# Attention stage: ordering between TensorE and ScalarE on the PSUM tile `at_pT`, shared by the transposes and the third remainder bank

A Trainium2 kernel in raw Bass, reviewed for correctness before it was run.

## The reference

~~~python
import numpy as np
import jax
import jax.numpy as jnp
def _softmax(x, axis=-1):
    return jax.nn.softmax(x, axis=axis)
def _gelu(x):
    return jax.nn.gelu(x, approximate=True)
def _silu(x):
    return jax.nn.silu(x)
def _sigmoid(x):
    return jax.nn.sigmoid(x)
def _layernorm(x, axis=-1, eps=1e-05):
    m = jnp.mean(x, axis=axis, keepdims=True)
    v = jnp.var(x, axis=axis, keepdims=True)
    return (x - m) / jnp.sqrt(v + eps)
def _scatter_add(tgt, idx, src, axis=0):
    return tgt.at[idx].add(src)
def _segment_sum(src, seg, n):
    return jax.ops.segment_sum(src, seg, n)
kernel_name = 'mk_early_fusion_embed_d1_tok_img768_r4_2223f8'
def setup_inputs(seed: int=0):
    np.random.seed(seed)
    _w = jnp.asarray
    def _rec_inputs():
        import jax
        import jax.numpy as jnp
        _rk = jax.random.key(seed)
        x = -0.000222058 + 0.999998 * jax.random.normal(jax.random.fold_in(_rk, 1), (32, 3, 84, 84), jnp.float32)
        x_txt = jax.random.randint(jax.random.fold_in(_rk, 51), (32, 128), 0, 12563, jnp.int32)
        return (x, x_txt)
    x, x_txt = _rec_inputs()
    def _L0_tok_setup():
        import jax, jax.numpy as jnp
        import numpy as np
        from jax import lax
        HIDDEN = 192
        C_IN = 3
        PATCH = 16
        SIDE = 32
        NUM_PATCHES = SIDE * SIDE
        def _position_ids(nb_h, nb_w):
            boundaries = np.arange(1.0 / SIDE, 1.0, 1.0 / SIDE, dtype=np.float32)
            frac_h = np.arange(0.0, 1.0 - 1e-06, 1.0 / nb_h, dtype=np.float32)
            frac_w = np.arange(0.0, 1.0 - 1e-06, 1.0 / nb_w, dtype=np.float32)
            bh = np.searchsorted(boundaries, frac_h, side='right')
            bw = np.searchsorted(boundaries, frac_w, side='right')
            return jnp.asarray((bh[:, None] * SIDE + bw).reshape(-1), dtype=jnp.int32)
        key = jax.random.key(seed)
        k1, k2, k3 = jax.random.split(key, 3)
        pixel_values = jax.random.normal(k1, (32, C_IN, 128, 128), dtype=jnp.float32)
        conv_w = jax.random.normal(k2, (HIDDEN, C_IN, PATCH, PATCH), dtype=jnp.float32) * 0.02
        conv_b = jnp.zeros((HIDDEN,), dtype=jnp.float32)
        pos_table = jax.random.normal(k3, (NUM_PATCHES, HIDDEN), dtype=jnp.float32) * 0.02
        return {'pixel_values': pixel_values, 'conv_w': conv_w, 'conv_b': conv_b, 'pos_table': pos_table}
    _L0_tok_all = _L0_tok_setup()
    _L0_tok_in = {k: v for k, v in _L0_tok_all.items() if k in ('conv_w', 'conv_b', 'pos_table')}
    del _L0_tok_all
    def _L0_txt_setup():
        import jax, jax.numpy as jnp
        import numpy as np
        VOCAB, N_TURNS, OUT_DIM, POLY_DEG, MAX_POS = (50257, 8, 192, 4, 512)
        B, S = (16, 512)
        LN_EPS = 1e-12
        key = jax.random.key(seed)
        k1, k2, k3, k4 = jax.random.split(key, 4)
        turns = jax.random.randint(k1, (VOCAB, N_TURNS), -10, 11).astype(jnp.float32)
        poly_coeffs = jax.random.normal(k2, (N_TURNS, POLY_DEG + 1, OUT_DIM), dtype=jnp.float32) * 0.02
        pos_table = jax.random.normal(k3, (MAX_POS, OUT_DIM), dtype=jnp.float32) * 0.02
        ln_gamma = jnp.ones((OUT_DIM,), dtype=jnp.float32)
        ln_beta = jnp.zeros((OUT_DIM,), dtype=jnp.float32)
        input_ids = jax.random.randint(k4, (B, S), 0, VOCAB)
        return {'turns': turns, 'poly_coeffs': poly_coeffs, 'pos_table': pos_table, 'ln_gamma': ln_gamma, 'ln_beta': ln_beta, 'input_ids': input_ids}
    _L0_txt_all = _L0_txt_setup()
    _L0_txt_in = {k: v for k, v in _L0_txt_all.items() if k in ('turns', 'poly_coeffs', 'pos_table', 'ln_gamma', 'ln_beta')}
    del _L0_txt_all
    def _L0_attn_setup():
        import jax, jax.numpy as jnp
        import numpy as np
        ALPHA = 0.35
        BITS_A = 8
        BITS_W = 8
        BITS_S = 4
        NUM_HEADS = 12
        def round_ln(x):
            y = jnp.floor(jnp.log2(x))
            up = x - 2.0 ** y > 2.0 ** (y + 1.0) - x
            return y + up.astype(x.dtype)
        def fq_act(x, bits=BITS_A):
            xmin = x.min()
            xmax = x.max()
            scale = jnp.maximum((xmax - xmin) / (2.0 ** bits - 1.0), 1e-08)
            zp = jnp.round(-xmin / scale)
            q = jnp.clip(jnp.round(x / scale) + zp, 0.0, 2.0 ** bits - 1.0)
            return ((q - zp) * scale, scale)
        def fq_weight(w, bits=BITS_W):
            wmax = jnp.maximum(jnp.abs(w).max(axis=1, keepdims=True), 1e-08)
            scale = wmax / (2.0 ** (bits - 1) - 1.0)
            q = jnp.clip(jnp.round(w / scale), -2.0 ** (bits - 1), 2.0 ** (bits - 1) - 1.0)
            return q * scale
        def _int_polynomial(x_int, sf):
            c0, c1, c2 = (0.35815147, 0.96963238, 1.0)
            b_int = jnp.floor(c1 / c0 / sf)
            c_int = jnp.floor(c2 / c0 / (sf * sf))
            z = x_int * (x_int + b_int) + c_int
            return (z, c0 * sf * sf)
        def _int_exp(x_int, sf):
            ln2 = -0.6931
            n = 30.0
            x0_int = jnp.floor(ln2 / sf)
            x_int = jnp.maximum(x_int, n * x0_int)
            qf = jnp.floor(x_int / x0_int)
            r = x_int - x0_int * qf
            exp_int, exp_sf = _int_polynomial(r, sf)
            exp_int = jnp.maximum(jnp.floor(exp_int * 2.0 ** (n - qf)), 0.0)
            return (exp_int, exp_sf / 2.0 ** n)
        def log_int_softmax(x, sf, bits=BITS_S):
            x_int = x / sf
            x_int = x_int - x_int.max(axis=-1, keepdims=True)
            exp_int, _ = _int_exp(x_int, sf)
            exp_sum = exp_int.sum(axis=-1, keepdims=True)
            BIG = 2.0 ** 31
            ratio = jnp.where(exp_int > 0.0, exp_sum / jnp.maximum(exp_int, 1.0), BIG)
            softmax_out = jnp.round(ratio)
            rounds = round_ln(jnp.maximum(softmax_out, 1.0))
            mask = rounds >= 2.0 ** bits
            qlog = jnp.clip(rounds, 0.0, 2.0 ** bits - 1.0)
            return jnp.where(mask, 0.0, 2.0 ** (-qlog))
        key = jax.random.key(seed)
        ks = jax.random.split(key, 5)
        B, N, C = (64, 197, 192)
        return {'x': jax.random.normal(ks[0], (B, N, C), jnp.float32), 'qkv_w': jax.random.normal(ks[1], (3 * C, C), jnp.float32) * 0.02, 'qkv_b': jax.random.normal(ks[2], (3 * C,), jnp.float32) * 0.02, 'proj_w': jax.random.normal(ks[3], (C, C), jnp.float32) * 0.02, 'proj_b': jax.random.normal(ks[4], (C,), jnp.float32) * 0.02}
    _L0_attn_all = _L0_attn_setup()
    _L0_attn_in = {k: v for k, v in _L0_attn_all.items() if k in ('qkv_w', 'qkv_b', 'proj_w', 'proj_b')}
    del _L0_attn_all
    def _L0_ffn_setup():
        import jax, jax.numpy as jnp
        import numpy as np
        B, T, H, F, E = (128, 32, 192, 768, 3)
        key = jax.random.key(seed)
        ks = jax.random.split(key, 4)
        s = 0.02
        return {'x': jax.random.normal(ks[0], (B, T, H), jnp.float32), 'Wg': jax.random.normal(ks[1], (E, H), jnp.float32) * s, 'W1': jax.random.normal(ks[2], (E, H, F), jnp.float32) * s, 'b1': jnp.zeros((E, F), jnp.float32), 'W2': jax.random.normal(ks[3], (E, F, H), jnp.float32) * s, 'b2': jnp.zeros((E, H), jnp.float32)}
    _L0_ffn_all = _L0_ffn_setup()
    _L0_ffn_in = {k: v for k, v in _L0_ffn_all.items() if k in ('Wg', 'W1', 'b1', 'W2', 'b2')}
    del _L0_ffn_all
    return {'x': x, 'x_txt': x_txt, 'L0_tok_conv_w': _L0_tok_in['conv_w'], 'L0_tok_conv_b': _L0_tok_in['conv_b'], 'L0_tok_pos_table': _L0_tok_in['pos_table'], 'L0_txt_turns': _L0_txt_in['turns'], 'L0_txt_poly_coeffs': _L0_txt_in['poly_coeffs'], 'L0_txt_pos_table': _L0_txt_in['pos_table'], 'L0_txt_ln_gamma': _L0_txt_in['ln_gamma'], 'L0_txt_ln_beta': _L0_txt_in['ln_beta'], 'L0_attn_qkv_w': _L0_attn_in['qkv_w'], 'L0_attn_qkv_b': _L0_attn_in['qkv_b'], 'L0_attn_proj_w': _L0_attn_in['proj_w'], 'L0_attn_proj_b': _L0_attn_in['proj_b'], 'L0_ffn_Wg': _L0_ffn_in['Wg'], 'L0_ffn_W1': _L0_ffn_in['W1'], 'L0_ffn_b1': _L0_ffn_in['b1'], 'L0_ffn_W2': _L0_ffn_in['W2'], 'L0_ffn_b2': _L0_ffn_in['b2']}
def reference(x, x_txt, L0_tok_conv_w, L0_tok_conv_b, L0_tok_pos_table, L0_txt_turns, L0_txt_poly_coeffs, L0_txt_pos_table, L0_txt_ln_gamma, L0_txt_ln_beta, L0_attn_qkv_w, L0_attn_qkv_b, L0_attn_proj_w, L0_attn_proj_b, L0_ffn_Wg, L0_ffn_W1, L0_ffn_b1, L0_ffn_W2, L0_ffn_b2):
    import jax
    import jax.numpy as jnp
    def _L0_tok_ref(pixel_values, conv_w, conv_b, pos_table):
        import jax, jax.numpy as jnp
        import numpy as np
        from jax import lax
        HIDDEN = 192
        C_IN = 3
        PATCH = 16
        SIDE = 32
        NUM_PATCHES = SIDE * SIDE
        def _position_ids(nb_h, nb_w):
            boundaries = np.arange(1.0 / SIDE, 1.0, 1.0 / SIDE, dtype=np.float32)
            frac_h = np.arange(0.0, 1.0 - 1e-06, 1.0 / nb_h, dtype=np.float32)
            frac_w = np.arange(0.0, 1.0 - 1e-06, 1.0 / nb_w, dtype=np.float32)
            bh = np.searchsorted(boundaries, frac_h, side='right')
            bw = np.searchsorted(boundaries, frac_w, side='right')
            return jnp.asarray((bh[:, None] * SIDE + bw).reshape(-1), dtype=jnp.int32)
        B, _, H, W = pixel_values.shape
        nb_h, nb_w = (H // PATCH, W // PATCH)
        patches = lax.conv_general_dilated(pixel_values, conv_w, window_strides=(PATCH, PATCH), padding='VALID', dimension_numbers=('NCHW', 'OIHW', 'NCHW'))
        patches = patches + conv_b[None, :, None, None]
        embeddings = patches.reshape(B, HIDDEN, nb_h * nb_w).transpose(0, 2, 1)
        pos_ids = _position_ids(nb_h, nb_w)
        pos_emb = pos_table[pos_ids]
        return embeddings + pos_emb[None, :, :]
    def _L0_txt_ref(turns, poly_coeffs, pos_table, ln_gamma, ln_beta, input_ids):
        import jax, jax.numpy as jnp
        import numpy as np
        VOCAB, N_TURNS, OUT_DIM, POLY_DEG, MAX_POS = (50257, 8, 192, 4, 512)
        B, S = (16, 512)
        LN_EPS = 1e-12
        b, s = input_ids.shape
        x = turns[input_ids]
        powers = x[..., None] ** jnp.arange(POLY_DEG + 1, dtype=x.dtype)
        emb = jnp.einsum('bstp,tpd->bsd', powers, poly_coeffs)
        emb = emb + pos_table[:s][None, :, :]
        mu = jnp.mean(emb, axis=-1, keepdims=True)
        var = jnp.mean(jnp.square(emb - mu), axis=-1, keepdims=True)
        out = (emb - mu) * jax.lax.rsqrt(var + LN_EPS) * ln_gamma + ln_beta
        return out
    def _L0_attn_ref(x, qkv_w, qkv_b, proj_w, proj_b):
        import jax, jax.numpy as jnp
        import numpy as np
        ALPHA = 0.35
        BITS_A = 8
        BITS_W = 8
        BITS_S = 4
        NUM_HEADS = 12
        def round_ln(x):
            y = jnp.floor(jnp.log2(x))
            up = x - 2.0 ** y > 2.0 ** (y + 1.0) - x
            return y + up.astype(x.dtype)
        def fq_act(x, bits=BITS_A):
            xmin = x.min()
            xmax = x.max()
            scale = jnp.maximum((xmax - xmin) / (2.0 ** bits - 1.0), 1e-08)
            zp = jnp.round(-xmin / scale)
            q = jnp.clip(jnp.round(x / scale) + zp, 0.0, 2.0 ** bits - 1.0)
            return ((q - zp) * scale, scale)
        def fq_weight(w, bits=BITS_W):
            wmax = jnp.maximum(jnp.abs(w).max(axis=1, keepdims=True), 1e-08)
            scale = wmax / (2.0 ** (bits - 1) - 1.0)
            q = jnp.clip(jnp.round(w / scale), -2.0 ** (bits - 1), 2.0 ** (bits - 1) - 1.0)
            return q * scale
        def _int_polynomial(x_int, sf):
            c0, c1, c2 = (0.35815147, 0.96963238, 1.0)
            b_int = jnp.floor(c1 / c0 / sf)
            c_int = jnp.floor(c2 / c0 / (sf * sf))
            z = x_int * (x_int + b_int) + c_int
            return (z, c0 * sf * sf)
        def _int_exp(x_int, sf):
            ln2 = -0.6931
            n = 30.0
            x0_int = jnp.floor(ln2 / sf)
            x_int = jnp.maximum(x_int, n * x0_int)
            qf = jnp.floor(x_int / x0_int)
            r = x_int - x0_int * qf
            exp_int, exp_sf = _int_polynomial(r, sf)
            exp_int = jnp.maximum(jnp.floor(exp_int * 2.0 ** (n - qf)), 0.0)
            return (exp_int, exp_sf / 2.0 ** n)
        def log_int_softmax(x, sf, bits=BITS_S):
            x_int = x / sf
            x_int = x_int - x_int.max(axis=-1, keepdims=True)
            exp_int, _ = _int_exp(x_int, sf)
            exp_sum = exp_int.sum(axis=-1, keepdims=True)
            BIG = 2.0 ** 31
            ratio = jnp.where(exp_int > 0.0, exp_sum / jnp.maximum(exp_int, 1.0), BIG)
            softmax_out = jnp.round(ratio)
            rounds = round_ln(jnp.maximum(softmax_out, 1.0))
            mask = rounds >= 2.0 ** bits
            qlog = jnp.clip(rounds, 0.0, 2.0 ** bits - 1.0)
            return jnp.where(mask, 0.0, 2.0 ** (-qlog))
        B, N, C = x.shape
        H = NUM_HEADS
        hd = C // H
        attn_scale = hd ** (-0.5)
        gmax = jnp.maximum(jnp.abs(x).max(axis=(0, 1)), 1e-08)
        wmax = jnp.maximum(jnp.abs(qkv_w).max(axis=0), 1e-08)
        cs = gmax ** ALPHA / wmax ** (1.0 - ALPHA)
        cs = 2.0 ** round_ln(cs)
        x_s = x / cs[None, None, :]
        w_s = qkv_w * cs[None, :]
        xq, _ = fq_act(x_s)
        wq = fq_weight(w_s)
        h = jnp.einsum('bnc,mc->bnm', xq, wq) + qkv_b
        h, _ = fq_act(h)
        qkv = h.reshape(B, N, 3, H, hd).transpose(2, 0, 3, 1, 4)
        q, k, v = (qkv[0], qkv[1], qkv[2])
        attn = jnp.einsum('bhnd,bhmd->bhnm', q, k) * attn_scale
        attn, a_scale = fq_act(attn)
        attn = log_int_softmax(attn, a_scale)
        out = jnp.einsum('bhnm,bhmd->bhnd', attn, v)
        out = out.transpose(0, 2, 1, 3).reshape(B, N, C)
        out, _ = fq_act(out)
        pw = fq_weight(proj_w)
        out = jnp.einsum('bnc,mc->bnm', out, pw) + proj_b
        out, _ = fq_act(out)
        return out
    def _L0_ffn_ref(x, Wg, W1, b1, W2, b2):
        import jax, jax.numpy as jnp
        import numpy as np
        B, T, H, F, E = (128, 32, 192, 768, 3)
        scores = jax.nn.softmax(jnp.mean(x, axis=1) @ Wg.T, axis=-1)
        _, idx = jax.lax.top_k(scores, 1)
        sel = idx[:, 0]
        h = jax.nn.gelu(jnp.einsum('bth,ehf->betf', x, W1) + b1[None, :, None, :], approximate=False)
        y = jnp.einsum('betf,efh->beth', h, W2) + b2[None, :, None, :]
        w = scores * jax.nn.one_hot(sel, E, dtype=scores.dtype)
        out = jnp.einsum('beth,be->bth', y, w)
        return out
    h = _L0_tok_ref(x, L0_tok_conv_w, L0_tok_conv_b, L0_tok_pos_table)
    h = jnp.concatenate([h, _L0_txt_ref(L0_txt_turns, L0_txt_poly_coeffs, L0_txt_pos_table, L0_txt_ln_gamma, L0_txt_ln_beta, x_txt)], axis=1)
    h = h + _L0_attn_ref(_layernorm(h, axis=-1), L0_attn_qkv_w, L0_attn_qkv_b, L0_attn_proj_w, L0_attn_proj_b)
    h = h + _L0_ffn_ref(_layernorm(h, axis=-1), L0_ffn_Wg, L0_ffn_W1, L0_ffn_b1, L0_ffn_W2, L0_ffn_b2)
    return h
_drawn_inputs = setup_inputs
def setup_inputs(seed=0):
    import zlib
    import numpy as np
    out = dict(_drawn_inputs(seed))
    spreads = {'L0_tok_conv_b': (0.0, 0.1),
     'L0_txt_ln_gamma': (1.0, 0.2),
     'L0_txt_ln_beta': (0.0, 0.1),
     'L0_ffn_b1': (0.0, 0.666),
     'L0_ffn_b2': (0.0, 0.1)}
    factors = {'L0_tok_pos_table': 6.754,
     'L0_txt_pos_table': 200.0,
     'L0_attn_qkv_b': 8.0,
     'L0_attn_proj_b': 2.85,
     'L0_ffn_Wg': 200.0}
    for name, (base, spread) in spreads.items():
        noise = np.random.default_rng([zlib.crc32(name.encode()), seed]).standard_normal(out[name].shape)
        drawn = base * np.exp(spread * noise) if base else spread * noise
        out[name] = jnp.asarray(drawn.astype(out[name].dtype))
    for name, factor in factors.items():
        out[name] = (out[name] * factor).astype(out[name].dtype)
    return out
~~~

## The kernel before

This version failed with a data race:

~~~text
PsumBankConflict: PSUM bank conflict (core 0): PE WRITE(at_pT) and the earlier Activation READ(at_pT) both use PSUM bank 5, partitions 0-31, and nothing orders them: the earlier instruction is Activation instruction #408 and engine PE is only synchronized with Activation instructions through #405. Two engines may not access one 2048-byte PSUM bank within the same 32-partition quadrant at the same time, reads included and whether or not their bytes overlap (here partitions 0-127 on Activation and 0-127 on PE): the bank is one single-ported RAM per partition and the hardware does not arbitrate. On trn2 the NEFF runs to completion and NRT reports TRAINIUM_NC_ERROR_TYPE_PSUM_COLLISION (NRT_EXEC_COMPLETED_WITH_ERR, code 1004), a colliding read can return corrupted data and a colliding Activation or DVE write is mostly dropped; measured for every pairing of a PE write, an Activation read or write and a DVE read or write in one block, clean across quadrants and across banks. Order the two with a semaphore wait, or put them on different banks. (neuron-cc's scheduler fences such pairs, in a pass concourse does not run; Tile serializes the accesses to each PSUM bank.)
Prior Instruction I-5047 : ACT Activation out=[dt.bfloat16@pT_all_set+1836:[[2316, 128], [1, 384]]] in=[dt.int16@at_pT_set+384:[[2048, 128], [1, 384]], 8384.5, 1, 0] func=ActivationFunctionType.Copy  update:S[at_ev_done]++1
[cut]
~~~

Parts that the change does not touch are left out, as marked.

~~~python
from contextlib import ExitStack
import numpy as np
import concourse.bass as bass
from concourse import mybir
ALU = mybir.AluOpType
ACT = mybir.ActivationFunctionType
F32 = mybir.dt.float32
BF16 = mybir.dt.bfloat16
F16 = mybir.dt.float16
I16 = mybir.dt.int16
U8, U16 = mybir.dt.uint8, mybir.dt.uint16
I32 = mybir.dt.int32
AX = mybir.AxisListType.X
RMAX = bass.bass_isa.ReduceOp.max
P = 128
B, NI, NT = 32, 25, 128
N = NI + NT
T = B * N
IW = N - 32
ID = 32 - NI
C = 192
CK = (128, 64)
G = B // 4
NTILE = B + G
H, HD = 12, 16
HT = H // 4
RT = H + HT
E, FF = 3, 768
KI = 6
FT = FF // P
BIG = 3.0e38
LEVELS = 255.0
ROUND = 12582912.0
EXPONENT = -8388608
LN2 = float(np.log(2.0))
V_UNIT = 2.0 ** 40
P_UNIT = 2.0 ** 111 / V_UNIT
PARTS = 3
WORD = 1024
NUDGE = 2.0 ** -13
SHARE = float(np.float32(4.0 / 9.0 * (1.0 + 2.0 ** -23)))
LOWER = 2.0 ** -64
RANKS = 255.5 * 128 + 0.5 - 128.0 * (254 - 64)
LAST, FIRST = 241.0 * 128, 16.0 * 128
def ds(start, size):
    return bass.ds(start, size)
class Ctx:
# ... lines 48 to 51 left out
    def sb(self, name, shape, dt=F32, stack=None):
        return (stack or self.stack).enter_context(self.nc.sbuf_tensor(name, shape, dt))
    def ps(self, name, shape, dt=F32, stack=None):
        return (stack or self.stack).enter_context(self.nc.psum_tensor(name, shape, dt))
    def sem(self, name):
        return self.stack.enter_context(self.nc.semaphore(name))
def embed(k, m):
    nc, d = k.nc, k.d
    Hres, xnT, ident = m["H"], m["xnT"], m["ident"]
    PIECES = 4
    HALVES = 3
    EARLY = 3
# ... lines 64 to 426 left out
def range_h(k, m):
    nc = k.nc
    xqT, wqT, wdT = m["xqT"], m["wqT"], m["wdT"]
    TILES, NCH, W, SLOTS, LAG = 5, 6, T // 12, 4, 2
    UNITS = NCH * TILES
# ... lines 432 to 511 left out
def quant_qkv(k, m):
    nc, d = k.nc, k.d
    xqT, xqI, wqT, qk, vt, vi = (m[x] for x in ("xqT", "xqI", "wqT", "qk", "vt", "vi"))
    NCH, W = B // 2, 2 * N
# ... lines 516 to 650 left out
def range_scores(k, m):
    W, RING, SLOTS = N // 2 + 1, 4, 4
    with ExitStack() as st:
# ... lines 654 to 666 left out
        CLEARED = 4
# ... lines 668 to 679 left out
        with k.nc.Block() as block:
# ... lines 681 to 740 left out
            def _(pe):
# ... lines 742 to 754 left out
                        pe.wait_ge(negated, n + 1)
                        pe.wait_ge(turned, n + 1)
                    if not (isinstance(n, int) and 3 * n + b < SLOTS):
                        pe.wait_ge(seen, n * 3 + b + 1 - SLOTS)
                    for i, (out, (q, minus, keys)) in enumerate(zip(parts(banks[:, slot(u, b), 1, :]), operands(n, u, b))):
                        pe.matmul(out, q, keys(first), start=(i == 0), stop=False, skip_group_check=True)
                        mm = pe.matmul(out, minus, keys(second), start=False, stop=True, skip_group_check=True)
                    mm.then_inc(parted, 1)
                def extremes(n, u, b):
                    pe.wait_ge(split, n * 3 + b + 1)
                    low, high = (parts(banks[:, slot(u, b), i, :]) for i in range(2))
                    for lo, hi, (q, minus, keys) in zip(low, high, operands(n, u, b)):
                        pe.matmul(lo, minus, keys(first), start=False, stop=True, skip_group_check=True)
                        mm = pe.matmul(hi, q, keys(second), start=False, stop=True, skip_group_check=True)
                    mm.then_inc(summed, 1)
                def body(n, u):
                    for b in range(3):
                        differences(n, u, b)
                        if b == 2:
                            extremes(n, u, 0)
                        elif not early(n, 1):
                            extremes(n - 1, (u - 1) % RING, b + 1)
                rows(pe, body)
                for b in (1, 2):
                    extremes(B - 1, (B - 1) % RING, b)
            @block.vector
            def _(v):
                link = chained(k, v)
                v.memset(zero[:, :], 0.0).then_inc(cleared, 1)
                v.memset(kbflat[:, :].bitcast(F32), 0.0).then_inc(cleared, 1)
                v.memset(m["kbflat"][:, :].bitcast(F32), 0.0).then_inc(own_ok, 1)
                v.tensor_tensor(own[:, :], ident[:, 0:RT], ident[:, RT:2 * RT], ALU.add).then_inc(own_ok, 1)
                v.wait_ge(own_ok, 2)
                v.tensor_tensor(own[:, :], own[:, :], ident[:, 2 * RT:3 * RT], ALU.add).then_inc(own_ok, 1)
                v.memset(vbd[:, :, :, :, :], 0.0).then_inc(own_ok, 1)
                def body(n, u):
                    for b in range(3):
                        v.wait_ge(summed, n * 3 + b + 1)
                        v.tensor_reduce(ends[:, :, n, 5 * b:5 * b + 5], banks[:, slot(u, b), :, 0:5 * W].rearrange("p i (t n) -> p i t n", n=W), AX, ALU.max).then_inc(seen, 1)
                rows(v, body)
                v.wait_ge(seen, 3 * B)
                rmax = ends[:, 1, :, :]
                flat = lambda x: x.rearrange("p b t -> p (b t)")
                link(v.tensor_reduce(mm1[:, 0:1], flat(rmax), AX, ALU.max))
                link(v.tensor_reduce(mm1[:, 1:2], flat(ends[:, 0, :, :]), AX, ALU.max))
                qh, qa = m["qh"], m["qa"]
                link(v.tensor_tensor(con[:, 0:1], qh[:, 0:1], qh[:, 0:1], ALU.mult))
                link(v.tensor_scalar(con[:, 0:1], con[:, 0:1], HD ** -0.5, None, ALU.mult))
                v.tensor_scalar(mm1[:, :], mm1[:, :], con[:, 0:1], None, ALU.mult).then_inc(sr, 1)
                v.wait_ge(sred, 3)
                quant_params(v, link, mm2, qa)
                inv = qa[:, 1:2]
                c = lambda i: con[:, i:i + 1]
                whole = flat(ends[:, 0, :, :])
                v.tensor_scalar(c(0), c(0), inv, None, ALU.mult)
                link(v.tensor_scalar(c(1), inv, 0.6931, 0.5, ALU.mult, ALU.add))
                v.tensor_scalar(flat(rmax), flat(rmax), c(0), None, ALU.mult)
                v.tensor_scalar(c(9), qa[:, 3:4], NUDGE, None, ALU.add)
                link(v.tensor_scalar(c(1), c(1), ROUND, ROUND, ALU.add, ALU.subtract))
                v.tensor_scalar(whole, flat(rmax), ROUND, ROUND, ALU.add, ALU.subtract)
                v.tensor_scalar(c(0), c(0), -1.0, None, ALU.mult)
                link(v.tensor_scalar(c(1), c(1), 256.0, None, ALU.min))
                v.reciprocal(c(4), c(0))
                link(v.tensor_scalar(c(8), c(1), -30.0, LEVELS, ALU.mult, ALU.add))
                v.scalar_tensor_tensor(flat(rmax), flat(rmax), NUDGE - 0.5, whole, ALU.add, ALU.max)
                link(v.tensor_scalar(c(8), c(8), 0.0, None, ALU.max))
                link(v.tensor_scalar(flat(rmax), flat(rmax), c(9), c(8), ALU.min, ALU.add))
                link(v.tensor_scalar(flat(rmax), flat(rmax), c(4), None, ALU.mult))
                part = lambda i: m["tops"][:, :, i, :]
                for i in range(PARTS):
                    link(v.tensor_copy(part(i), rmax))
                    if i < PARTS - 1:
                        link(v.tensor_tensor(rmax, rmax, part(i), ALU.subtract))
def attention(k, m):
    NB = RT // 3
    HALF = 8
    CHUNK = 8
    GROUPS = 3
    ROOM = (-1, 0, -2, 1, 2)
    with ExitStack() as st:
        sb = lambda n, s, t=F32: k.sb(n, s, t, st)
        s = m["at_stage"]
        vt, vbd, con, identb = (m[x] for x in ("vt", "vbd", "con", "identb"))
        pick, tops, line = m["pick"], m["tops"], m["line"]
        c = lambda i: con[:, i:i + 1]
        word, pw, oct_ = (sb(x, [P, RT, N], I16) for x in ("word", "pow2", "octave"))
        dist = word[:, :, :].bitcast(U8).rearrange("p t (n two) -> p t n two", two=2)[:, :, :, 0]
        identh, steph = sb("ident_half", [P, P], F16), sb("octave_step", [P, P], F16)
        ex, top = sb("expo", [P, RT, N]), sb("weight_top", [P, RT, N])
        tot, inv = sb("total", [P, RT]), sb("inv_total", [P, RT])
        topT, row_top = sb("top_rows", [P, B // 2, P], BF16), sb("row_top", [P, 2, P], BF16)
        old = m["vi"].rearrange("p g c -> p (g c)")
        vs = old[:, 0:6 * P].rearrange("p (u c) -> p u c", u=2)
        vbs, zero = sb("v_image_row", [P, 2, HT * 4 * HD], BF16), sb("zero_column", [P, 2], BF16)
        pi, pk = sb("p_image", [P, H, 32], BF16), sb("p_both", [P, HT, 32], BF16)
        pall = sb("pT_all", [P, H * N + HT * (P + 32)], BF16)
        ptT = pall[:, 0:H * N].rearrange("p (h n) -> p h n", n=N)
        piT = pall[:, H * N:H * N + HT * P].rearrange("p (t n) -> p t n", n=P)
        pjT = pall[:, H * N + HT * P:H * N + HT * (P + 32)].rearrange("p (t n) -> p t n", n=32)
        high = top[:, :, :].bitcast(BF16).rearrange("p w (n two) -> p w n two", two=2)[:, :, :, 1]
        banks, rem = k.ps("at_banks", [P, 3, 512], F32, st), k.ps("at_rem", [P, 2, 512], F32, st)
        pT, po = k.ps("at_pT", [P, 2, 1024], BF16, st), k.ps("at_out", [P, 512], F32, st)
        sem = lambda *names: (k.sem("at_" + y) for y in names)
        set_up, top_first, topT_ps, topT_sb = sem("set_up", "top_first", "topT_ps", "topT_sb")
        words_set, evicted, oct_done, pw_done, rem_done, sq_done = sem("words_set", "evicted", "oct_done", "pw_done", "rem_done", "sq_done")
        e_done, tot_done, inv_done, w_done, y_done, i_done = sem("e_done", "tot_done", "inv_done", "w_done", "y_done", "i_done")
        pi_done, pj_index, pk_done, pj_done, tr_done, ev_done, pv_done, out_done = sem(
            "pi_done", "pj_index", "pk_done", "pj_done", "tr_done", "ev_done", "pv_done", "out_done")
        pj_loaded, a_done = k.sem("pj_loaded"), k.sem("at_a_done")
        vs_in, top_in = ([k.sem(f"at_{x}{u}") for u in range(2)] for x in ("vs_in", "top_in"))
        halves = (slice(0, HALF), slice(HALF, RT))
        flat = lambda a, r: a[:, r, :].rearrange("p w n -> p (w n)")
        bank = lambda a, b: a[:, 3 * b:3 * b + 3, :].rearrange("p w n -> p (w n)")
        def rem_at(u, b):
            if b == 2:
                return pT[:, u, :].bitcast(F32)[:, 0:3 * N]
            return rem[:, b % 3, 0:3 * N]
        def steps(eng, body):
            for kk in range(4):
                body(kk // 2, kk % 2)
            with eng.Fori(2, B // 2 - 1) as i:
                for kk in range(2):
                    body(i, kk)
            for kk in range(4):
                body(B // 2 - 1 + kk // 2, kk % 2)
        def batch(i, kk, lag):
            if isinstance(i, int) and not 0 <= i * 2 + kk - lag < B:
                return None
            return i * 2 + kk - lag, (kk - lag) % 2, i + (kk - lag) // 2
        def first(n, count):
            return isinstance(n, int) and n < count
        def chunks_at(i, kk):
            if not isinstance(i, int) or i > 0:
                return ()
            return ((1,), (2, 3))[kk]
        def rows_of(chunk):
            low = 64 * (chunk // 2)
            return topT[low:low + PARTS * RT, chunk % 2 * CHUNK:(chunk % 2 + 1) * CHUNK, :].rearrange("p n q -> p (n q)")
        with k.nc.Block() as block:
            @block.gpsimd
            def _(pool):
                pool.memset(word[:, :, :], WORD).then_inc(words_set, 1)
            @block.sync
            def _(sp):
                def values(n, u):
                    if not first(n, 2):
                        sp.wait_ge(pv_done, n - 1)
                    sp.dma_start(vs[:, u, :], vt[:, n, :]).then_inc(vs_in[u], 16)
                    sp.dma_start(vbs[:, u, :], vbd[:, n, :, :, :].rearrange("p t j f -> p (t j f)")).then_inc(vs_in[u], 16)
                def row(n, u, upper):
                    s.load(sp, n, u)
                    low = 64 * upper
                    sp.dma_start(row_top[0:PARTS * RT, u, :], topT[low:low + PARTS * RT, n - upper * (B // 2), :]).then_inc(top_in[u], 16)
                    values(n - 2, u)
                for t, x in ((m["pj_raw"], "wproj"), (m["pj_brow"], "projb")):
                    sp.dma_start(t[:, :, :] if x == "wproj" else t[:, :], k.d[x]).then_inc(pj_loaded, 16)
                sp.wait_ge(topT_sb, 1)
                for u in range(2):
                    row(2 + u, u, 0)
                for u in range(2):
                    row(4 + u, u, 0)
                sp.wait_ge(topT_sb, B // CHUNK)
                with sp.Fori(3, B // 4) as i:
                    for u in range(2):
                        row(i * 2 + u, u, 0)
                with sp.Fori(B // 4, B // 2) as i:
                    for u in range(2):
                        row(i * 2 + u, u, 1)
                for u in range(2):
                    values(B - 2 + u, u)
            @block.tensor
            def _(pe):
                def turn_tops(chunk):
                    if chunk >= 2:
                        pe.wait_ge(topT_sb, chunk - 1)
                    if chunk == 2:
                        pe.wait_ge(sq_done, 3)
                    for j in range(CHUNK):
                        mm = pe.transpose(pT[0:PARTS * RT, chunk % 2, j * P:(j + 1) * P],
                                          tops[:, chunk * CHUNK + j, :, :].rearrange("p i t -> p (i t)"), identb[:, :])
                    mm.then_inc(topT_ps, 1)
                def scores(n, u, half, which):
                    for b in which:
                        if b == 0:
                            s.ready(pe, n, half, u)
                            if first(n, 2):
                                pe.wait_ge(top_first, 1)
                            else:
                                pe.wait_ge(top_in[u], half * 16)
                        if not (first(n, 1) and b < 3):
                            pe.wait_ge(evicted, n * NB + ROOM[b])
                        s.scores_at(pe, n, u, b, banks[:, b % 3, :], row_top[:, u, :], pick)
                def remainder(n, u, which):
                    pe.wait_ge(evicted, n * NB + NB)
                    pe.wait_ge(oct_done, n + 1)
                    for b in which:
                        if b > 2:
                            pe.wait_ge(sq_done, n * NB + b - 2)
                        elif b == 2 and first(n, 2):
                            pe.wait_ge(topT_sb, 1 if u == 0 else CHUNK // 2)
                        elif b < 2 and not first(n, 1):
                            pe.wait_ge(sq_done, n * NB + b - 1)
                        out = rem_at(u, b)
                        pe.matmul(out, identh[:, :], bank(word, b).bitcast(F16), start=True, stop=False)
                        pe.matmul(out, steph[:, :], bank(oct_, b).bitcast(F16), start=False, stop=True).then_inc(rem_done, 1)
                def turn(n, u, which):
                    for g in which:
                        pe.wait_ge(i_done, n * 2 + min(g, 1) + 1)
                        if g == GROUPS - 1:
                            pe.wait_ge(pi_done, n + 1)
                        slot = (u + g) % 2
                        if first(n, 1) and g < 2:
                            pe.wait_ge(topT_sb, 3 + slot)
                        else:
                            pe.wait_ge(ev_done, n * GROUPS + g - 1)
                        if g == 1:
                            pe.wait_ge(sq_done, n * NB + NB + 3)
                        for j in range(6):
                            t = 6 * g + j
                            src = high[:, t, 0:NT] if t < RT else pi[:, 4 * (t - RT):4 * (t - RT) + 4, :].rearrange("p j n -> p (j n)")
                            mm = pe.transpose(pT[:, slot, j * P:(j + 1) * P], src, identb[:, :])
                        mm.then_inc(tr_done, 1)
                def weighted(n, u, half):
                    pe.wait_ge(pj_done, n + 1)
                    pe.wait_ge(vs_in[u], half * 32 + 32)
                    if u == 0:
                        if not first(n, 1):
                            pe.wait_ge(out_done, half)
                        pe.matmul(po[:, 0:1], identb[:, :], zero[:, 0:1], start=True, stop=False, skip_group_check=True)
                    block = lambda b: (32 * ((6 * u + b) % 4), (6 * u + b) // 4 * N)
                    for t in range(HT):
                        lhs = vbs[:, u, t * 4 * HD:(t + 1) * 4 * HD]
                        p, q = block(2 * t)
                        pe.matmul(po[p:p + 64, q:q + NT], lhs, piT[:, t, :], start=False, stop=False, skip_group_check=True)
                        pe.matmul(po[p:p + 64, q + NT:q + N], lhs, pjT[:, t, ID:32], start=False, stop=False, skip_group_check=True)
                    for h in (0, 2, 4, 6, 1, 3, 5, 7, 8, 10, 9, 11):
                        p, q = block(h // 2)
                        mm = pe.matmul(po[p:p + 32, q:q + N], vs[:, u, h * 32:h * 32 + 32], ptT[:, h, :],
                                       start=False, stop=(h == H - 1), skip_group_check=True)
                    mm.then_inc(pv_done, 1)
                def body(i, kk):
                    now, last, nxt = batch(i, kk, 0), batch(i, kk, 2), batch(i, kk, -1)
                    if now is not None:
                        n, u, half = now
                        scores(n, u, half, range(3, NB))
                    for chunk in chunks_at(i, kk):
                        turn_tops(chunk)
                    if last is not None:
                        turn(last[0], last[1], (0, 1))
                    if nxt is not None:
                        scores(*nxt, (0,))
                    if last is not None:
                        turn(last[0], last[1], (2,))
                    if nxt is not None:
                        scores(*nxt, (1, 2))
                    if now is not None:
                        remainder(n, u, range(NB))
                    if last is not None:
                        weighted(*last)
                turn_tops(0)
                pe.wait_ge(set_up, 4)
                scores(0, 0, 0, range(0, 3))
                steps(pe, body)
            @block.scalar
            def _(act):
                def keep_tops(chunk):
                    act.wait_ge(topT_ps, chunk + 1)
                    if chunk == 0:
                        act.activation(row_top[0:PARTS * RT, :, :].rearrange("p u q -> p (u q)"), pT[0:PARTS * RT, 0, 0:2 * P], ACT.Copy).then_inc(top_first, 1)
                    act.activation(rows_of(chunk), pT[0:PARTS * RT, chunk % 2, :], ACT.Copy).then_inc(topT_sb, 1)
                rank = lambda out, x: act.activation(out, x.bitcast(I16), ACT.Copy, bias=RANKS)
                def distances(n):
                    if not first(n, 1):
                        act.wait_ge(rem_done, n * NB)
                    for b in range(NB):
                        act.wait_ge(s.scored, n * NB + b + 1)
                        act.activation(dist[:, 3 * b:3 * b + 3, :], banks[:, b % 3, 0:3 * N].rearrange("p (t n) -> p t n", n=N), ACT.Copy, scale=per_step).then_inc(evicted, 1)
                def corner(n):
                    if not first(n, 1):
                        act.wait_ge(tr_done, n * GROUPS)
                        act.wait_ge(pk_done, n)
                    act.wait_ge(i_done, n * 2 + 2)
                    act.activation(pi[:, :, :].bitcast(I16), high[:, 0:H, IW:N].bitcast(I16), ACT.Copy).then_inc(pi_done, 1)
                    rank(pk[:, :, :], high[:, H:RT, IW:N]).then_inc(pj_index, 1)
                def ranks(n, u):
                    if not first(n, 1):
                        act.wait_ge(pv_done, n)
                    for g in range(GROUPS):
                        slot = pT[:, (u + g) % 2, :]
                        act.wait_ge(tr_done, n * GROUPS + g + 1)
                        if g < 2:
                            rank(ptT[:, 6 * g:6 * g + 6, 0:NT], slot[:, 0:6 * P].rearrange("p (h n) -> p h n", n=P)).then_inc(ev_done, 1)
                        else:
                            rank(ptT[:, :, NT:N], slot[:, 0:3 * P].rearrange("p (h n) -> p h n", n=32)[:, :, ID:32])
                            rank(piT[:, :, :], slot[:, 3 * P:6 * P].rearrange("p (t n) -> p t n", n=P)).then_inc(ev_done, 1)
                def both_shares(n):
                    act.wait_ge(inv_done, n + 1)
                    if not first(n, 1):
                        act.wait_ge(pj_index, n)
                    for t in range(H, RT):
                        ins = act.activation(top[:, t, :], ex[:, t, :], ACT.Copy, scale=inv[:, t:t + 1])
                    ins.then_inc(a_done, 1)
                def line_of(n, h):
                    act.wait_ge(w_done, n * 2 + h + 1)
                    if h == 1:
                        act.wait_ge(a_done, n + 1)
                    act.activation(flat(line, halves[h]), flat(top, halves[h]), ACT.Copy, scale=LOWER / 3.0, bias=1.5 * LOWER).then_inc(y_done, 1)
                def squares(n, u, which):
                    if not first(n, 1):
                        act.wait_ge(w_done, n * 2 - (1 if which[0] == 0 else 0))
                    for b in which:
                        act.wait_ge(rem_done, n * NB + b + 1)
                        act.activation(bank(ex, b), rem_at(u, b), ACT.Square, scale=2.0 ** 24, bias=c(5)).then_inc(sq_done, 1)
                def collect(n, pair):
                    act.wait_ge(pv_done, n + 1)
                    act.activation(out_f32(m)[:, pair, :], po[:, 0:HT * N], ACT.Copy, scale=P_UNIT).then_inc(out_done, 1)
                def body(i, kk):
                    now, mid, last, gone = (batch(i, kk, lag) for lag in range(4))
                    if now is not None:
                        distances(now[0])
                    if gone is not None and gone[1] == 1:
                        collect(gone[0], gone[2])
                    for chunk in chunks_at(i, kk):
                        keep_tops(chunk)
                    if last is not None:
                        corner(last[0])
                        ranks(last[0], last[1])
                    if mid is not None:
                        both_shares(mid[0])
                    for h, which in enumerate(((0, 1), (2, 3, 4))):
                        if mid is not None:
                            line_of(mid[0], h)
                        if now is not None:
                            squares(now[0], now[1], which)
                act.wait_ge(words_set, 1)
                act.wait_ge(set_up, 4)
                per_step = act.alloc_register("per_step")
                act.load(per_step, con[0:1, 0:1].bitcast(I32))
                keep_tops(0)
                steps(act, body)
                collect(B - 1, B // 2 - 1)
            @block.vector
            def _(v):
                link, inv_step = chained(k, v), m["qa"][:, 1:2]
                v.tensor_scalar(c(5), inv_step, 0.96963238 / 0.35815147, 0.5, ALU.mult, ALU.subtract)
                v.tensor_scalar(steph[:, :], identb[:, :], c(1), -0.5, ALU.mult, ALU.mult).then_inc(set_up, 1)
                link(v.tensor_tensor(c(6), inv_step, inv_step, ALU.mult))
                v.tensor_scalar(c(5), c(5), ROUND, ROUND, ALU.add, ALU.subtract)
                v.tensor_copy(identh[:, :], identb[:, :]).then_inc(set_up, 1)
                link(v.tensor_scalar(c(6), c(6), 1.0 / 0.35815147, 0.5, ALU.mult, ALU.subtract))
                v.tensor_scalar(c(5), c(5), 0.5, None, ALU.mult)
                v.tensor_scalar(c(4), c(8), -1.0, 0.5 - WORD, ALU.mult, ALU.add)
                v.reciprocal(c(3), c(1))
                link(v.tensor_scalar(c(6), c(6), ROUND, ROUND, ALU.add, ALU.subtract))
                v.tensor_tensor(c(7), c(5), c(5), ALU.mult)
                v.tensor_scalar(c(4), c(4), c(3), 2047.5, ALU.mult, ALU.add)
                link(v.scalar_tensor_tensor(c(5), c(1), float(WORD), c(5), ALU.mult, ALU.subtract))
                v.tensor_tensor(c(7), c(6), c(7), ALU.subtract)
                link(v.tensor_scalar(c(5), c(5), c(8), float(WORD), ALU.subtract, ALU.subtract))
                v.memset(row_top[:, :, :], 0.0).then_inc(set_up, 1)
                v.memset(zero[:, :], 0.0).then_inc(set_up, 1)
                def body(i, kk):
                    yf, yb, yj = batch(i, kk, 0), batch(i, kk, 1), batch(i, kk, 2)
                    if yf is not None:
                        nf = yf[0]
                    if yb is not None:
                        nb = yb[0]
                        v.wait_ge(pw_done, nb + 1)
                        for t in range(RT):
                            if t % 3 == 0:
                                v.wait_ge(sq_done, nb * NB + t // 3 + 1)
                            ins = v.scalar_tensor_tensor(ex[:, t, :], ex[:, t, :], c(7), pw[:, t, :].bitcast(BF16),
                                                         ALU.add, ALU.mult, accum_out=tot[:, t:t + 1])
                        ins.then_inc(e_done, 1)
                    if yb is not None:
                        v.wait_ge(e_done, nb + 1)
                        v.tensor_scalar(tot[:, :], tot[:, :], LOWER, SHARE, ALU.max, ALU.mult).then_inc(tot_done, 1)
                    if yf is not None:
                        v.wait_ge(evicted, nf * NB + NB)
                        if not first(nf, 1):
                            v.wait_ge(rem_done, nf * NB)
                        v.tensor_scalar(oct_[:, :, :], word[:, :, :], c(3), c(4), ALU.mult, ALU.add).then_inc(oct_done, 1)
                    if yb is not None:
                        v.wait_ge(tot_done, nb + 1)
                        v.reciprocal(inv[:, :], tot[:, :]).then_inc(inv_done, 1)
                    if yf is not None:
                        v.wait_ge(oct_done, nf + 1)
                        v.tensor_scalar(pw[:, :, :], oct_[:, :, :], -128.0, 128.0 * (2048 + 63), ALU.mult, ALU.add).then_inc(pw_done, 1)
                    if yb is not None:
                        v.wait_ge(inv_done, nb + 1)
                        if not first(nb, 1):
                            v.wait_ge(pj_index, nb)
                        for h, half in enumerate(halves):
                            if not first(nb, 1):
                                v.wait_ge(tr_done, nb * GROUPS - 1 + h)
                            heads = slice(half.start, min(half.stop, H))
                            share = inv[:, heads].unsqueeze(2).to_broadcast([P, heads.stop - heads.start, N])
                            v.tensor_tensor(top[:, heads, :], ex[:, heads, :], share, ALU.mult).then_inc(w_done, 1)
                    if yj is not None:
                        nj = yj[0]
                        v.wait_ge(pj_index, nj + 1)
                        if not first(nj, 1):
                            v.wait_ge(pv_done, nj)
                        v.transpose(pjT.rearrange("p t n -> p (t n)"), pk[:, :, :].rearrange("p t n -> p (t n)")).then_inc(pk_done, 1)
                        v.wait_ge(ev_done, nj * GROUPS + GROUPS)
                        v.wait_ge(pk_done, nj + 1)
                        v.tensor_scalar(pall[:, :].bitcast(U16), pall[:, :], LAST, FIRST, ALU.subtract, ALU.min).then_inc(pj_done, 1)
# ... lines 1162 to 1182 left out
def project(k, m):
    ident, identb, qh, qo, qp, wb, diag, brow, ones, top_out, w1h, w1l, w2h, w2l = (
        m[x] for x in ("ident", "identb", "qh", "qo", "qp", "pj_wb", "pj_diag", "pj_brow", "pj_ones", "pj_top", "w1h", "w1l", "w2h", "w2l"))
    PAIRS, CHUNKS, SLOTS = B // 2, 4, 4
    UNITS = PAIRS + G // 2
    WT = 4
    with ExitStack() as st:
# ... lines 1190 to 1200 left out
        Y = m["Y"]
# ... lines 1202 to 1514 left out
def experts(k, m):
    out, Hres = k.d["out"], m["H"]
    X, w1h, w1l, w2h, w2l, sel, gw, gwi, b2, b1s = (m[x] for x in ("X", "w1h", "w1l", "w2h", "w2l", "sel", "gw", "gwi", "b2", "b1s"))
    RING = SLOTS = 4
    HI, BOTH, LO = slice(0, NT), slice(IW, IW + 64), slice(N + 32, N + 32 + NT)
# ... lines 1520 to 1731 left out
def layout(i):
# ... lines 1733 to 1742 left out
    r["posimg"] = np.tile(pos, (4, 1))
    rows = lambda a: np.broadcast_to(a, (P, a.shape[-1]))
    r["convb"], r["gamma"], r["beta"] = rows(f["L0_tok_conv_b"]), rows(f["L0_txt_ln_gamma"]), rows(f["L0_txt_ln_beta"])
    r["postxt"] = np.tile(f["L0_txt_pos_table"][:NT], (1, 2))
# ... lines 1747 to 1782 left out
def kernel(**inputs):
# ... lines 1784 to 1787 left out
    d = {n: nc.dram_tensor("in_" + n, a.shape, mybir.dt.from_np(a.dtype), kind="ExternalInput").ap() for n, a in arrays.items()}
    d["out"] = nc.dram_tensor("out_0", (B, N, C), F32, kind="ExternalOutput").ap()
# ... lines 1790 to 1794 left out
~~~

## The change

The attention pipeline has only eight PSUM banks, so the third remainder block of each batch (`b == 2`) is placed in the `pT` slot that the weight transposes also use. The change makes TensorE wait, before it writes that block, until ScalarE has evacuated the last transpose group of the batch two earlier from the same slot. The first two batches keep their existing wait on `topT_sb`. From the third batch on, the remainder is ordered by `ev_done`, which counts three evacuations per batch.

~~~diff
--- before.py
+++ after.py
@@ -951,8 +951,10 @@
                         if b > 2:
                             pe.wait_ge(sq_done, n * NB + b - 2)
                         elif b == 2 and first(n, 2):
                             pe.wait_ge(topT_sb, 1 if u == 0 else CHUNK // 2)
+                        elif b == 2:
+                            pe.wait_ge(ev_done, n * GROUPS - GROUPS)
                         elif b < 2 and not first(n, 1):
                             pe.wait_ge(sq_done, n * NB + b - 1)
                         out = rem_at(u, b)
                         pe.matmul(out, identh[:, :], bank(word, b).bitcast(F16), start=True, stop=False)
~~~

## The check

The check is the build for the chip, then a run in the instruction-level simulator with its race detector on. The run must end, and the outputs must be finite and agree with the reference within bounds. The ways it can end:

A. it passes
B. a data race: two accesses to the same memory (SBUF, PSUM or DRAM) that nothing orders, a PSUM bank conflict among them
C. a semaphore race: a wait that different increments can meet, or an increment or clear that is not ordered with a wait and can change what the wait sees
D. deadlock or hang: instructions wait on each other for ever, whether the build finds the cycle, the simulator stops, or the run times out
E. NaN or inf turns up in an output or on the way
F. wrong values: finite, but they differ from the reference by more than the check allows
G. a read of memory that was never written or still holds another tile's data, or an access out of bounds
H. the build refuses the kernel: no space, an operand or instruction that the hardware rules do not allow, or a check of the builder such as low-precision accumulation
I. the chip stops the program with an error

## The review, before the run

**The new wait.** `rem_at(u, 2)` is `pT[:, u, :]`, which is bank 5 for u=0 and bank 6 for u=1. In the trip where `now` is n, TensorE runs `turn(n-2)` and then `remainder(n)`. Group g of `turn` uses slot `(u + g) % 2`, so group 2 of batch n-2 is the last earlier user of slot u.

ScalarE reads it in `ranks(n-2)`, whose third `ev_done` increment brings the count to 3(n-2)+3 = 3n-3. The added `pe.wait_ge(ev_done, n * GROUPS - GROUPS)` asks for exactly that. For n=2 it is 3, which covers the reported pair (Activation #408, the `piT` rank of batch 0).

**Can the new wait block?** In the same trip ScalarE runs `distances(n)`, `corner(n-2)` and `ranks(n-2)` before `squares(n)`. `ranks(n-2)` needs `tr_done` from turns already issued, and `pv_done` n-2 from the trip before. Nothing there needs `remainder(n)`, so there is no cycle.

**Other writes to `pT`.**
- Group 0 waits for `ev_done` 3m-1, which covers group 1 of batch m-1 in the same slot. Safe.
- Group 2 waits for 3m+1, which covers group 0 of the same batch. Safe.
- Group 1 waits for 3m, which covers group 2 of batch m-1. It must also wait for the square that reads `remainder(m+1)` block 2 in that slot. `pe.wait_ge(sq_done, n * NB + NB + 3)` supplies this as 5(m+1)+3.
- In the first trips, `remainder(0)` waits for `topT_sb` 1 and `remainder(1)` for 4. `turn_tops(2)` waits for `sq_done` 3, and `turn(0)` for `topT_sb` 3 and 4. Safe.

**The end of the pipeline.** `NB = RT // 3` is 5. `squares` runs for each batch 0..31 and adds five per batch, so `sq_done` ends at 160.

`turn` lags by two trips, so its last call is in `body(16, 1)`, where `batch(16, 1, 2)` gives n=31. The wait at g=1 then asks for 31*5 + 5 + 3 = 163. Batch 30 asks for 158 and is met. Batch 31 asks for the squares of a batch 32 that does not exist; `batch(i, kk, 0)` returns None there, so neither `remainder` nor `squares` runs.

The wait has no guard for the last batch. No visible instruction except `squares` increments `sq_done`. The left-out tail of the vector block could do so in every trip only by upsetting its own wait on `nb * NB + t // 3 + 1`.

If so, TensorE stops at group 1 of batch 31. ScalarE then waits in `ranks(31)` for `tr_done` 95, and `weighted(31)` and the last `collect` never run. The earlier run stopped at the bank conflict around n=2 and could not reach this trip.

**Other things checked.**
- `banks`: `ROOM = (-1, 0, -2, 1, 2)` matches the previous user of `b % 3` in each case. Safe.
- `rem`: b=3 and b=4 wait for squares 0 and 1 of the batch; b=0 and b=1 wait for squares 3 and 4 of the previous batch. Safe.
- `word` and `oct_`: rewritten only after `rem_done` n*NB, and the remainder itself waited for `oct_done`. Safe.
- `ex`: `squares` waits for `w_done` 2n-1 and then 2n, matching the halves that blocks 0..1 and 2..4 touch. Safe.
- `po`: `out_done` half is met by `collect` of the previous pair, and the `start=True` zero column opens the bank once per pair. Safe.
- `vs` and `vbs`: two DMAs of 16 per batch against `half * 32 + 32`, reused after `pv_done` n-1. Safe.
- PSUM space: 3 + 2 + 2 + 1 = 8 banks. The fp32 view takes 459 of 512 columns.
- Numerics: the edit changes none.

The place that deserves the least trust is the g=1 wait on `sq_done` in `turn` for the last batch.

Chances: A 5%, B 4%, C 1%, D 86%, E 1%, F 1%, G 1%, H 1%, I 0%.

Forecast: D

## The result

The version deadlocked.

~~~text
DeadlockException: Deadlock detected!
simulate(): machine quiescent with 21 timeline(s) still parked — deadlock:
  core 0 I-4940: parked on DeviceAcquire { device: Engine { engine: PE, component: WAIT_STAGE }, role: OTHER, parts: DeviceParts { mask: 65535, mode: 0 } }
  core 0 I-4940: parked on SemWait { wait: SyncWait { sync_type: semaphore, id: 189, ant_name: Some("at_sq_done"), wait_mode: sem_ge_imm, wait_value: Some(163), wait_reg: None }, receive_overhead_ns: 29 }
  core 0 I-4941: parked on DeviceAcquire { device: Engine { engine: PE, component: WAIT_STAGE }, role: OTHER, parts: DeviceParts { mask: 65535, mode: 0 } }
  core 0 I-4942: parked on DeviceAcquire { device: Engine { engine: PE, component: WAIT_STAGE }, role: OTHER, parts: DeviceParts { mask: 65535, mode: 0 } }
  core 0 I-4943: parked on DeviceAcquire { device: Engine { engine: PE, component: WAIT_STAGE }, role: OTHER, parts: DeviceParts { mask: 65535, mode: 0 } }
  core 0 I-4944: parked on DeviceAcquire { device: Engine { engine: PE, component: WAIT_STAGE }, role: OTHER, parts: DeviceParts { mask: 65535, mode: 0 } }
  core 0 I-4945: parked on DeviceAcquire { device: Engine { engine: PE, component: WAIT_STAGE }, role: OTHER, parts: DeviceParts { mask: 65535, mode: 0 } }
  core 0 I-4948: parked on DeviceAcquire { device: Engine { engine: PE, component: WAIT_STAGE }, role: OTHER, parts: DeviceParts { mask: 65535, mode: 0 } }
  core 0 I-5437: parked on SemWait { wait: SyncWait { sync_type: semaphore, id: 200, ant_name: Some("at_tr_done"), wait_mode: sem_ge_imm, wait_value: Some(95), wait_reg: None }, receive_overhead_ns: 8 }
  core 0 I-5439: parked on DeviceAcquire { device: Engine { engine: Activation, component: WAIT_STAGE }, role: OTHER, parts: DeviceParts { mask: 65535, mode: 0 } }
  core 0 I-5440: parked on DeviceAcquire { device: Engine { engine: Activation, component: WAIT_STAGE }, role: OTHER, parts: DeviceParts { mask: 65535, mode: 0 } }
  core 0 I-5442: parked on DeviceAcquire { device: Engine { engine: Activation, component: WAIT_STAGE }, role: OTHER, parts: DeviceParts { mask: 65535, mode: 0 } }
  core 0 I-5915: parked on SemWait { wait: SyncWait { sync_type: semaphore, id: 201, ant_name: Some("at_ev_done"), wait_mode: sem_ge_imm, wait_value: Some(96), wait_reg: None }, receive_overhead_ns: 11 }
  core 0 I-5942: parked on DeviceAcquire { device: Engine { engine: Activation, component: WAIT_STAGE }, role: OTHER, parts: DeviceParts { mask: 65535, mode: 0 } }
[cut]
~~~

## The repair

A later version passed the same check. Against the failing version:

~~~diff
--- before.py
+++ after.py
@@ -963,19 +963,19 @@
                     for g in which:
                         pe.wait_ge(i_done, n * 2 + min(g, 1) + 1)
                         if g == GROUPS - 1:
                             pe.wait_ge(pi_done, n + 1)
                         slot = (u + g) % 2
                         if first(n, 1) and g < 2:
                             pe.wait_ge(topT_sb, 3 + slot)
                         else:
                             pe.wait_ge(ev_done, n * GROUPS + g - 1)
-                        if g == 1:
+                        if g == 1 and not (isinstance(n, int) and n == B - 1):
                             pe.wait_ge(sq_done, n * NB + NB + 3)
                         for j in range(6):
                             t = 6 * g + j
                             src = high[:, t, 0:NT] if t < RT else pi[:, 4 * (t - RT):4 * (t - RT) + 4, :].rearrange("p j n -> p (j n)")
                             mm = pe.transpose(pT[:, slot, j * P:(j + 1) * P], src, identb[:, :])
                         mm.then_inc(tr_done, 1)
                 def weighted(n, u, half):
                     pe.wait_ge(pj_done, n + 1)
                     pe.wait_ge(vs_in[u], half * 32 + 32)
~~~

## Why

**The fault.** The line at fault stands in `turn`, in both versions, and the change does not touch it:

`if g == 1:`
`pe.wait_ge(sq_done, n * NB + NB + 3)`

It asks for the square that reads block 2 of `remainder(n + 1)`, which lies in the `pT` slot that group 1 of batch n is about to overwrite. Every batch n asks for work of batch n+1, and the last batch has no successor.

**The count.** `NB = RT // 3` is 5. `sq_done` is incremented, in all the lines printed, only by `squares`, once for each of five blocks. `squares` runs when `batch(i, kk, 0)` is not None, which is for batches 0 to 31, so the count ends at 32 * 5 = 160.

`turn` lags by two trips. In `body(16, 1)`, `batch(16, 1, 2)` gives n = 31, and the wait asks for 31 * 5 + 5 + 3 = 163. In `body(16, 0)` and `body(16, 1)`, `batch(i, kk, 0)` is None, so `remainder` and `squares` do not run there. The last batch that can pass is 30, which asks for 158.

**How the message comes about.**
- In `body(16, 1)` TensorE issues group 0 of `turn(31, ...)`, which brings `tr_done` from 93 to 94, and then reaches group 1.
- The `ev_done` wait there asks for 31 * 3 + 0 = 93, which batches 0 to 30 supply. The next wait is `at_sq_done` at 163, and it is never met. This is the value in the tool's list.
- ScalarE, in `ranks(31)`, passes group 0 and then waits for `tr_done` 31 * 3 + 1 + 1 = 95, which group 1 would have supplied. The list shows `at_tr_done` at 95.
- The vector engine's `v.wait_ge(ev_done, nj * GROUPS + GROUPS)` is 96 for batch 31, and `ev_done`, counted from the code, stands at 94. The list shows `at_ev_done` at 96.

This is a chain, not a cycle. ScalarE waits for TensorE, the vector engine waits for ScalarE, and TensorE waits for an increment that no instruction carries.

**What the change did.** The added wait, `pe.wait_ge(ev_done, n * GROUPS - GROUPS)`, is sound. It orders the third remainder block after the last evacuation of batch n-2. The run before stopped at the bank conflict. This run got past it to the end of the pipeline, where the older fault showed. The wait is still present in the version that passes.

**The repair.** The one changed line is `if g == 1 and not (isinstance(n, int) and n == B - 1):`. It drops the wait for batch 31 only. The trips of the last four bodies are unrolled in Python (`for kk in range(4)` after the `Fori`), so n is an integer there and the guard applies. The `Fori` runs i to 14, so it reaches n = 27 at most in `turn`.

It is a cure. Batch 31 has u = 1, so its group 1 uses slot 0. No `remainder(32)` is ever written there, so there is no square to wait for. The remaining user of slot 0 is group 2 of batch 30, and the unchanged `ev_done` wait for 93 covers it. For all other batches the wait stays, and there the square it asks for exists. The later version passed the same check, race detector included.

**Not settled.** The list is cut, and the value of `sq_done` at the stop is not printed; 160 is counted from the code. Some lines at the end of the vector block are left out, but the park at 163 shows that they added nothing sufficient.

## On a chip

The fault would do harm on a chip: TensorE would wait for a semaphore value that no instruction supplies, and the kernel would hang until the runtime's timeout. This rests on the count in the code and on the Trainium skill, page "Debugging Trainium Hangs", which names unsatisfiable semaphore waits as a cause of kernel hangs. No chip run is shown.

## The review in hindsight

The review was right, and the deciding step was to carry the lagged call to its last trip: "`turn` lags by two trips, so its last call is in `body(16, 1)`, where `batch(16, 1, 2)` gives n=31." It then set the total of increments, 160, against the demand, "31*5 + 5 + 3 = 163". The tool's list shows the same value, and also the `tr_done` 95 that the review predicted for ScalarE.

Two further steps helped. It looked beyond the edited lines to the other waits on the same PSUM slot, and it asked what the earlier run could not have reached: "The earlier run stopped at the bank conflict around n=2 and could not reach this trip." It also cleared the added wait itself with a count, so the hang was not laid to the wrong line. The review left open what the hidden lines of the vector block might increment and said why that was unlikely; the run bears it out.

## What to carry to other kernels

In a software pipeline, a wait that asks for the next iteration's work must be evaluated at the last iteration, where that work does not exist: compare the largest value waited for with the total number of increments. When a change removes an early stop such as a reported race, the rest of the program may run for the first time, so check the prologue and epilogue of every wait in the stage and not only the edited one. A guard that drops such a wait is a cure only if no access remains in that iteration that nothing but the dropped wait orders.
